# Two graph attention layers, causal self-attention and sparse mixture-of-experts on 625 nodes

A Trainium2 kernel in raw Bass, and a series of changes to it. Each change is traced through the code, then its result is given.

The kernel is one program per engine, ordered only by semaphores, with T = 5 tiles of 125 nodes and D = 768. PE makes numbered PSUM items in plan order, counts them in `made`, and reuses `SLOTS = 4` slots of two banks: `free` holds item i until item i - 4 has been emptied by the scalar engine or DVE. In the attention block `Wv`, `Wq` and `Wk` are each loaded into a staging area, and the scalar engine writes the float16 high half (`w_high`) before DVE writes the low half (`w_low`). PE then multiplies high and low halves in three products per chunk. Pool handles the normalisation roots, the epilogue scaling, the zero fills and the mask, and slots of `area` are reused from stage to stage.

## The inputs

The reference program's inputs, by name, type and shape:

~~~text
x: float32 [625, 768]
src: int32 [20000]
dst: int32 [20000]
L0_gnn_W1: float32 [768, 1024]
L0_gnn_a_src1: float32 [4, 256]
L0_gnn_a_dst1: float32 [4, 256]
L0_gnn_b1: float32 [1024]
L0_gnn_g1: float32 [1024]
L0_gnn_be1: float32 [1024]
L0_gnn_Wr1: float32 [768, 1024]
L0_gnn_br1: float32 [1024]
L0_gnn_W2: float32 [1024, 768]
L0_gnn_a_src2: float32 [1, 768]
L0_gnn_a_dst2: float32 [1, 768]
L0_gnn_b2: float32 [768]
L0_gnn_g2: float32 [768]
L0_gnn_be2: float32 [768]
L0_gnn_Wr2: float32 [1024, 768]
L0_gnn_br2: float32 [768]
L0_ffn_ln1_g: float32 [768]
L0_ffn_ln1_b: float32 [768]
L0_ffn_ln2_g: float32 [768]
L0_ffn_ln2_b: float32 [768]
L0_ffn_Wq: float32 [12, 768, 64]
L0_ffn_Wk: float32 [12, 768, 64]
L0_ffn_Wv: float32 [12, 768, 64]
L0_ffn_Wp: float32 [768, 768]
L0_ffn_bp: float32 [768]
L0_ffn_Wg: float32 [768, 8]
L0_ffn_W1: float32 [8, 768, 3072]
L0_ffn_b1: float32 [8, 3072]
L0_ffn_W2: float32 [8, 3072, 768]
L0_ffn_b2: float32 [8, 768]
~~~

## The kernel

This version passes the check below. Parts that the changes do not touch are left out, as marked.

~~~python
from contextlib import ExitStack
import concourse.bass as bass
from concourse import mybir
F32, F16, I32, U32 = mybir.dt.float32, mybir.dt.float16, mybir.dt.int32, mybir.dt.uint32
ACT = mybir.ActivationFunctionType
ALU = mybir.AluOpType
AX_X = mybir.AxisListType.X
BIG = 1e30
BANK = 512
SLOT = 2 * BANK
SLOTS = 4
def item_plan(T, HEADS, FH, FC):
    plan = [(("edges",), "D"), (("bounds",), "D")]
    plan += [(("x0T", t), "AD"[t % 2]) for t in range(T)]
    for t in range(T):
        plan += [(("xl1", t), "A"), (("count", t), "D")]
    for layer, heads in ((1, HEADS), (2, 1)):
        if layer == 2:
            for t in range(T + 1):
                if t < T:
                    plan.append((("h1T", t), "D"))
                if t >= 1:
# ... lines 23 to 60 left out
def gnn_moe_kernel(nc, x, src, dst, g_W1, g_as1, g_ad1, g_b1, g_g1, g_be1, g_Wr1, g_br1, g_W2, g_as2, g_ad2,
                   g_b2, g_g2, g_be2, g_Wr2, g_br2, ln1_g, ln1_b, ln2_g, ln2_b, Wq, Wk, Wv, Wp, bp, Wg,
                   W1, b1, W2, b2, out):
    N, D = x.shape
    NE = src.shape[0]
    P = 125
    T = N // P
    HEADS, HID = g_as1.shape
    HC = HEADS * HID
    FH, _, HS = Wq.shape
    E, _, DF = W1.shape
    KD, KH = D // 128, HC // 128
    FC = FH * HS // 128
    G, J = 40, NE // (40 * P)
    assert T * P == N and G * J * P == NE and FC * 128 == FH * HS and HS == 64
    SCALE = float(D) ** -0.5
    EPS = 1e-5
    PP, NP = P + 1, N + 1
    C, CW = 6, DF // 6
    CK = CW // 128
    assert CW == BANK and C % 2 == 0
    BR = 128
    NB = T + E - 1
# ... lines 84 to 89 left out
    hs_dram = nc.dram_tensor("sorted_tokens", [(NB + 2) * BR, D], F32, kind="Internal").ap()
    ys_dram = nc.dram_tensor("sorted_results", [(NB + 2) * BR, D], F32, kind="Internal").ap()
    with ExitStack() as ctx:
        def sem(name):
            return ctx.enter_context(nc.semaphore(name))
        SW = 6144
        area = ctx.enter_context(nc.sbuf_tensor("area", [128, 6 * SW], F32))
        TW, XW, CWD = KH * (N + 1), T * D, T * N
        low = ctx.enter_context(nc.sbuf_tensor("low", [128, TW + 2 * XW + CWD], F32))
        psum = ctx.enter_context(nc.psum_tensor("psum", [128, SLOTS * SLOT], F32))
        def A(slot, at, n, parts=128):
            return area[0:parts, slot * SW + at:slot * SW + at + n]
        def v3(ap, a):
            return ap.rearrange("p (a b) -> p a b", a=a)
        T_ = low[:, 0:TW]
        X_ = low[0:P, TW:TW + XW]
        S_ = low[0:P, TW + XW:TW + 2 * XW]
        C_ = low[0:P, TW + 2 * XW:TW + 2 * XW + CWD]
# ... lines 108 to 115 left out
        def parts(slot, n):
            return [A(slot, q * n // 2, n // 2).bitcast(F16) for q in range(2)]
        SCALE_UP = 64.0
        staged = A(5, 0, KH * D)
        w2_parts, wr2_parts = parts(0, KH * D), parts(1, KH * D)
        row_a = [A(2, 0, HC, P), A(2, HC, HC, P)]
        AHEAD_G = 4
# ... lines 123 to 138 left out
        row_a2 = [A(2, 4096, D, P), A(2, 4096 + D, D, P)]
        wv_parts, wq_parts, wk_parts, wp_parts = (parts(s, KD * D) for s in (0, 4, 1, 1))
        wk_staged = A(3, 0, KD * D)
        hT_raw = [A(2, T * D + q * KD * P, KD * P) for q in range(2)]
        wp_staged = [A(4, 2 * T * 128, KD * D // 2), A(0, T * D, KD * D // 2)]
        hT = OT = [v3(T_[:, q * KD * (N + 1) // 2:(q + 1) * KD * (N + 1) // 2].bitcast(F16), KD) for q in range(2)]
        QW, KW = T * PP // 2, FC * NP // 2
# ... lines 146 to 148 left out
        QT = [[v3(q_places[2 * h + part].bitcast(F16), T) for part in range(2)] for h in range(FH)]
        KT = [v3(A(3, part * KW, KW).bitcast(F16), FC) for part in range(2)]
        Vt = [v3(A(2, part * T * D // 2, T * D // 2, P).bitcast(F16), T) for part in range(2)]
        O = v3(A(0, 0, T * D, P), T)
# ... lines 153 to 156 left out
        ROWS = 5
# ... lines 158 to 167 left out
        RING = 4
# ... lines 169 to 174 left out
        def carve(n):
            at_t[0] += n
            assert at_t[0] <= 4400
            return T_[:, at_t[0] - n:at_t[0]]
# ... lines 179 to 182 left out
        UNITS = [(w, c, q) for s in range(1, C + 2) for w, c in ((1, s - 1), (2, s - 2)) if 0 <= c < C
                 for q in range(2)]
        U = len(UNITS)
# ... lines 186 to 188 left out
        def unit_parts(u):
            w, c, q = UNITS[u]
            n = (KD if w == 1 else CK) // 2
            return [part[:, q * n:(q + 1) * n, :] for part in (w1_s if w == 1 else w2_s)[c]]
        def raw_view(u):
            return v3(raw[u % RING], (KD if UNITS[u][0] == 1 else CK) // 2)
        smalls = ctx.enter_context(nc.sbuf_tensor("smalls", [128, 528], F32))
        carved = [0]
        def small(parts, *shape, dt=F32):
            n = 1
            for k in shape:
                n *= k
            v = smalls[0:parts, carved[0]:carved[0] + n]
            carved[0] += n
            assert carved[0] <= 528
            if dt is not F32:
                v = v.bitcast(dt)
            return v3(v, shape[0]) if len(shape) == 2 else v
# ... lines 207 to 223 left out
        def scratch(parts, *shape):
            n = shape[0] * (shape[1] if len(shape) == 2 else 1)
            v = A(2, at2[0], n, parts)
            at2[0] += n
            assert at2[0] <= SW
            return v3(v, shape[0]) if len(shape) == 2 else v
# ... lines 230 to 242 left out
        w1g_in, wr1g_in, w2g_in, wr2g_in = sem("w1g_in"), sem("wr1g_in"), sem("w2g_in"), sem("wr2g_in")
        wq_in, wk_in, wv_in, wp_in, late_in = sem("wq_in"), sem("wk_in"), sem("wv_in"), sem("wp_in"), sem("late_in")
        consts = sem("consts")
        made = sem("made")
# ... lines 247 to 263 left out
        weights_split = sem("weights_split")
        w_high, w_low = sem("w_high"), sem("w_low")
        h1_high, hT_high, hT_low, OT_high = sem("h1_high"), sem("hT_high"), sem("hT_low"), sem("OT_high")
        inverted = sem("inverted")
# ... lines 268 to 280 left out
        def place(name, n=SLOT, parts=128):
            s = item[name] % SLOTS
            return psum[0:parts, s * SLOT:s * SLOT + n]
        def free(pe, name):
            if item[name] >= SLOTS:
                who, n = emptied[item[name] - SLOTS]
                pe.wait_ge(act_emptied if who == "A" else dve_emptied, n)
        def done(eng, name):
            eng.wait_ge(made, item[name] + 1)
        def was_emptied(eng, name):
            who, n = emptied[item[name]]
            eng.wait_ge(act_emptied if who == "A" else dve_emptied, n)
        def tview(name, k, n, parts=128):
            return v3(place(name, k * 128, parts), k)[:, :, 0:n]
        def bcast(row, parts):
            return bass.AP(tensor=row.tensor, offset=row.offset, ap=[[0, parts], [1, row.shape[0]]])
        def spread(ap, shape, keep):
            steps = [[0, shape[1]], [0, shape[2]]]
            steps[keep - 1] = [1, shape[keep]]
            return bass.AP(tensor=ap.tensor, offset=ap.offset, ap=[[ap.ap[0][0], shape[0]], *steps])
        PARTS = ((0, 0), (0, 1), (1, 0))
        POOL_UNITS = [u for u in range(U) if u % 3 == 2]
        def wait_split(eng, a, u, back_=0):
            mine = POOL_UNITS if u in POOL_UNITS else [k for k in range(U) if k not in POOL_UNITS]
            eng.wait_ge(pool_low_ok if u in POOL_UNITS else dve_low_ok,
                        a * len(mine) + (1 + back_) * len(mine) + mine.index(u) + 1)
        def wait_chunk(eng, a, w, c):
            wait_split(eng, a, unit_of[w, c, 1])
            if (unit_of[w, c, 1] in POOL_UNITS) != (unit_of[w, c, 0] in POOL_UNITS):
                wait_split(eng, a, unit_of[w, c, 0])
        HALVES = (slice(0, 64), slice(64, 128))
        AHEAD, PER_STEP = 3, U // (C + 2)
        assert U % (C + 2) == 0
        def slice_(convert, a, b, k):
            for u in range(k * PER_STEP, (k + 1) * PER_STEP):
                convert(a, b, u)
        def expert_blocks(eng, convert, first_tokens, block_steps):
# ... lines 318 to 321 left out
            with eng.Fori(0, blocks) as b:
# ... lines 323 to 326 left out
                SPLIT = C + 2 - AHEAD
# ... lines 328 to 343 left out
        def _(sp):
# ... lines 345 to 358 left out
            done(sp, ("count", T - 1))
            sp.dma_start(v3(staged, KH), g_W2.rearrange("(k p) n -> p k n", p=128)).then_inc(w2g_in, 16)
            sp.wait_ge(epi_c, T)
            for n, a in (("br2", g_br2), ("b2", g_b2), ("g2", g_g2), ("be2", g_be2)):
# ... lines 363 to 365 left out
            done(sp, ("h1T", T - 1))
            sp.dma_start(v3(staged, KH), g_Wr2.rearrange("(k p) n -> p k n", p=128)).then_inc(wr2g_in, 16)
            def load_heads(whole, W, signal):
                for k in range(KD):
                    sp.dma_start(v3(whole, KD)[:, k, :].rearrange("p (h s) -> p h s", h=FH),
                                 W[:, k * 128:(k + 1) * 128, :].rearrange("h p s -> p h s")).then_inc(signal, 16)
            sp.wait_ge(weights_split, 2)
            load_heads(staged[:, 0:KD * D], Wv, wv_in)
            done(sp, ("agg", 2, T - 1))
            for t in range(T):
                sp.dma_start(total[:, t, :], x[t * P:(t + 1) * P, :]).then_inc(x2_in, 16)
            sp.wait_ge(w_low, 1)
            load_heads(staged[:, 0:KD * D], Wq, wq_in)
            sp.wait_ge(epi_b, 2 * T)
            load_heads(wk_staged, Wk, wk_in)
            done(sp, ("KT", FC - 1))
            for q, half_ in enumerate(wp_staged):
# ... lines 383 to 411 left out
        def _(pool):
            n = [0]
            def link(ins):
                n[0] += 1
                ins.then_inc(pstep, 1)
                pool.wait_ge(pstep, n[0])
# ... lines 418 to 421 left out
            link(pool.memset(zero16, 0.0))
            link(pool.memset(half, -0.5))
            link(pool.memset(big, BIG))
            link(pool.iota(iota16[:, 0:N], pattern=[[1, N]], base=0, channel_multiplier=0,
                           allow_small_or_imprecise_dtypes=True))
            link(pool.iota(first_node, pattern=[[P, T]], base=0, channel_multiplier=0,
                           allow_small_or_imprecise_dtypes=True))
            link(pool.iota(g_i[:, 0:1], pattern=[[1, 1]], base=1, channel_multiplier=1,
                           allow_small_or_imprecise_dtypes=True))
            pool.iota(g_i[:, 1:2], pattern=[[1, 1]], base=G, channel_multiplier=-1,
                      allow_small_or_imprecise_dtypes=True).then_inc(consts, 1)
            zeros = zero16.bitcast(F32)
            zsrc = bass.AP(tensor=zeros.tensor, offset=zeros.offset, ap=[[zeros.ap[0][0], 128], [0, NB + 2], [1, 256]])
            for rows in (hs_dram, ys_dram):
                for c in range(0, D, 256):
                    pool.dma_start(rows.rearrange("(q p) n -> p q n", p=BR)[:, :, c:c + 256],
                                   zsrc).then_inc(padded, 16)
            norms = [0]
            def inverse_root(t0, t1):
                norms[0] += 1
                pool.wait_ge(var_ok, norms[0])
                link(pool.tensor_scalar(rstd[:, t0:t1], mv[:, t0:t1, 1], EPS, None, ALU.add))
                pool.tensor_tensor(rstd[:, t0:t1], rstd[:, t0:t1], half[:, t0:t1], ALU.pow).then_inc(rstd_ok, 1)
            inverse_root(0, T)
            def split(loaded, n, whole, high_low):
                pool.wait_ge(loaded, n)
                link(pool.tensor_scalar(whole, whole, SCALE_UP, None, ALU.mult))
                link(pool.tensor_copy(high_low[0], whole))
                pool.tensor_tensor(high_low[1], whole, high_low[0], ALU.subtract).then_inc(weights_split, 1)
            done(pool, ("xl1", T - 1))
            split(w2g_in, 16, staged, w2_parts)
            inverse_root(0, T)
            pool.wait_ge(rows1_in, 64)
            for t in range(T):
                pool.wait_ge(epi_a, t + 1)
                link(pool.tensor_tensor(agg1[:, t, :], agg1[:, t, :], row1["g1"], ALU.mult))
                pool.tensor_tensor(agg1[:, t, :], agg1[:, t, :], row1["be1"], ALU.add).then_inc(epi_b, 1)
            split(wr2g_in, 16, staged, wr2_parts)
            pool.wait_ge(rows2_in, 64)
            link(pool.tensor_tensor(row2["be2"], row2["be2"], row2["br2"], ALU.add))
            inverse_root(0, T)
            for t in range(T + 1):
                if t < T:
                    pool.wait_ge(epi_a, T + t + 1)
                    link(pool.tensor_tensor(agg2[:, t, :], agg2[:, t, :], row2["g2"], ALU.mult))
                    pool.tensor_tensor(agg2[:, t, :], agg2[:, t, :], row2["be2"], ALU.add).then_inc(epi_b, 1)
                if t >= 1:
                    inverse_root(t - 1, t)
                    inverse_root(t - 1, t)
            pool.wait_ge(w_low, 2)
            link(pool.memset(A(5, 0, 19 * QW), 0.0))
            link(pool.memset(A(4, KD * D, 4 * QW), 0.0))
            pool.memset(q_places[-1], 0.0).then_inc(zeroed, 1)
            pool.wait_ge(w_low, 3)
            link(pool.memset(causal, 0.0))
            link(pool.affine_select(out=causal[:, N - P:N], in_=causal[:, N - P:N], compare_op=ALU.is_ge, fill=-BIG,
                                    base=0, pattern=[[-1, P]], channel_multiplier=1))
            pool.wait_ge(hT_low, T)
            link(pool.memset(ones16, 1.0))
            link(pool.memset(before, 1.0))
            link(pool.affine_select(out=before, in_=before, compare_op=ALU.is_gt, fill=0.0,
                                    base=0, pattern=[[1, P]], channel_multiplier=-1))
            link(pool.memset(zero8, 0.0))
            link(pool.iota(block_no, pattern=[[1, NB]], base=0, channel_multiplier=0, allow_small_or_imprecise_dtypes=True))
            link(pool.iota(iota8, pattern=[[1, E]], base=0, channel_multiplier=0, allow_small_or_imprecise_dtypes=True))
            pool.iota(desc8, pattern=[[-1, E]], base=E, channel_multiplier=0,
                      allow_small_or_imprecise_dtypes=True).then_inc(consts, 1)
            for q in range(2):
                rows = slice(q * KD * D // 2, (q + 1) * KD * D // 2)
                split(wp_in, 32, wp_staged[q], [part[:, rows] for part in wp_parts])
            done(pool, ("OT", 0))
            pool.memset(A(2, 0, T * 64 + D), 0.0).then_inc(zeroed, 1)
            for t in range(T):
                inverse_root(t, t + 1)
            pool.wait_ge(padded, 32 * (D // 256))
            pool.wait_ge(ln_done["n2"], T)
            pool.wait_ge(routed, 1)
            for t in range(T):
                pool.indirect_dma_start(hs_dram, bass.IndirectOffsetOnAxis(ap=pos_i[:, t:t + 1], axis=0),
                                        n2[:, t, :], None).then_inc(scattered, 16)
            pool.wait_ge(scattered, 16 * T)
            pool.sem_inc(pool_low_ok, len(POOL_UNITS))
            blocks = pool.value_load(nblocks[0:1, 0:1], min_val=1, max_val=NB)
            with pool.Fori(0, blocks) as b:
                a = pool.value_load(tab[0:1, 1, bass.ds(b, 1)], min_val=0, max_val=E - 1)
                is_first = pool.value_load(tab[0:1, 2, bass.ds(b, 1)], min_val=0, max_val=1)
                with pool.If(is_first > 0):
                    for u in POOL_UNITS:
                        high_, low_ = unit_parts(u)
                        pool.wait_ge(high_ok, a * U + (u + 1))
                        pool.tensor_tensor(low_, raw_view(u), high_, ALU.subtract).then_inc(pool_low_ok, 1)
            pool.wait_ge(all_stored, 1)
            for t in range(T):
                pool.indirect_dma_start(back[t], None, ys_dram,
                                        bass.IndirectOffsetOnAxis(ap=pos_i[:, t:t + 1], axis=0)).then_inc(gathered[t], 16)
        @block.scalar
        def _(act):
            last = [-1]
            def emptied_by(name, ins):
                assert plan[item[name]][1] == "A" and item[name] > last[0]
                last[0] = item[name]
                ins.then_inc(act_emptied, 1)
            def copy(name, dst, src):
                done(act, name)
                emptied_by(name, act.activation(dst, src, ACT.Copy))
            for t in range(T):
# ... lines 528 to 530 left out
            def no_edge(d):
                act.wait_ge(counted, d + 1)
                act.activation(absent[:, d, :], counts[:, d, :], ACT.Relu, scale=-BIG, bias=big).then_inc(absent_ok, 1)
# ... lines 534 to 547 left out
                    act.activation(oh_src[:, bass.ds(i % AHEAD_G * (J * NP) + (J - 1) * NP, N)], distance[:, 0:N],
                                   ACT.Relu, scale=-1.0, bias=ones[0:P, 0:1]).then_inc(src_act_ready[d], 1)
                copy(("xl1", d), xl1[:, d, :], place(("xl1", d), HC, P))
                if d >= 1:
                    no_edge(d - 1)
            no_edge(T - 1)
            def xl2_copy(t):
                done(act, ("xl2", t))
                emptied_by(("xl2", t), act.activation(xl2[:, t, :], place(("xl2", t), D, P), ACT.Copy, scale=1.0 / SCALE_UP))
            for layer, heads in ((1, HEADS), (2, 1)):
                if layer == 2:
                    for t in range(T):
                        done(act, ("h1T", t))
                        act.activation(h1T[0][:, :, t * P:(t + 1) * P], tview(("h1T", t), KH, P), ACT.Copy).then_inc(h1_high, 1)
                        if t >= 1:
                            xl2_copy(t - 1)
                    xl2_copy(T - 1)
                n, before_ = heads * T, 0 if layer == 1 else HEADS * T
                for i in range(n + 2):
                    g = before_ + i
                    def probT_copy():
                        if i >= 4:
                            done(act, ("agg", layer, i - 4))
                        copy(("probT", layer, i - 2), probT[i % 2], tview(("probT", layer, i - 2), T, P, P))
                    def source_row(h):
                        copy(("src_row", layer, h), src_row[h % 2], place(("src_row", layer, h), N, P))
                    if i < n:
                        h, t = divmod(i, T)
                        if i == 0:
                            source_row(0)
                        if t == 0:
                            was_emptied(act, ("src_row", layer, h))
                        if i >= 4:
                            done(act, ("probT", layer, i - 4))
                        act.activation(zbuf[g % 4], src_row[h % 2], ACT.Identity, scale=-1.0,
                                       bias=a_dst[:, t, h:h + 1]).then_inc(pair_ok, 1)
                    if 1 <= i <= n:
                        act.wait_ge(neg_ok, g)
                        act.activation(zbuf[(g - 1) % 4], zbuf[(g - 1) % 4], ACT.Exp, scale=-1.0,
                                       bias=negm[:, (g - 1) % 4:(g - 1) % 4 + 1]).then_inc(exp_ok, 1)
                    if i >= 2:
                        probT_copy()
                    if i % T == T - 2 and i // T + 1 < heads:
                        source_row(i // T + 1)
            def V_high(t):
                done(act, ("V", t))
                act.activation(Vt[0][:, t, :], place(("V", t), D, P), ACT.Copy, scale=1.0 / SCALE_UP).then_inc(part_high, 1)
            def weights_high(loaded, whole, high_low):
                act.wait_ge(loaded, 16 * KD)
                act.activation(high_low[0], whole, ACT.Copy, scale=SCALE_UP).then_inc(w_high, 1)
            done(act, ("agg", 2, T - 1))
            weights_high(wv_in, staged[:, 0:KD * D], wv_parts)
            act.wait_ge(small_in, 80)
            for t in range(T):
                if t == 2:
                    weights_high(wq_in, staged[:, 0:KD * D], wq_parts)
                done(act, ("hT", t))
                if t >= 2:
                    act.wait_ge(hT_low, t - 1)
                raw_ = v3(hT_raw[t % 2], KD)
                for k in range(KD):
                    ins = act.activation(raw_[:, k, :], tview(("hT", t), KD, P)[:, k, :],
                                         ACT.Identity, scale=cols[:, 0, k:k + 1], bias=cols[:, 1, k:k + 1])
                emptied_by(("hT", t), ins)
                was_emptied(act, ("hT", t))
                act.activation(hT[0][:, :, t * P:(t + 1) * P], raw_, ACT.Copy).then_inc(hT_high, 1)
                if t >= 1:
                    V_high(t - 1)
            V_high(T - 1)
            act.wait_ge(zeroed, 1)
            for c in range(FC):
                if c == 1:
                    weights_high(wk_in, wk_staged, wk_parts)
                done(act, ("QT", c))
                for q, rows in enumerate(HALVES):
                    ins = act.activation(QT[2 * c + q][0][rows, :, 0:P], v3(place(("QT", c), N), T)[rows], ACT.Copy,
                                         scale=1.0 / SCALE_UP)
                ins.then_inc(part_high, 1)
            for c in range(FC):
                done(act, ("KT", c))
                act.activation(KT[0][:, c, 0:N], place(("KT", c), N), ACT.Copy, scale=1.0 / SCALE_UP).then_inc(part_high, 1)
            n = T * FH
            for i in range(n + 3):
                if 2 <= i < n + 2:
                    if i >= 4:
                        done(act, ("pv", i - 4))
                    k = (i - 2) // FH + 1
                    done(act, ("attT", i - 2))
                    act.activation(attT[i % 2][0][:, 0:k, 0:P], tview(("attT", i - 2), k, P, P),
                                   ACT.Copy).then_inc(part_high, 1)
                if i < n:
                    was_emptied(act, ("score", i))
                    if i >= 4:
                        was_emptied(act, ("pv", i - 4))
                    w = (i // FH + 1) * P
                    act.activation(abuf[i % ROWS][:, 0:w], abuf[i % ROWS][:, 0:w], ACT.Exp, scale=-1.0,
                                   bias=negm[:, i % 4:i % 4 + 1],
                                   accum_out=rsum[:, i % 4:i % 4 + 1]).then_inc(sc_exp, 1)
            for t in range(T):
                done(act, ("OT", t))
                act.activation(OT[0][:, :, t * P:(t + 1) * P], tview(("OT", t), KD, P), ACT.Copy).then_inc(OT_high, 1)
            copy(("b1T",), v3(b1T, 2), v3(place(("b1T",), 256), 2)[:, :, 0:96])
            act.wait_ge(zeroed, 2)
            act.activation(b2_parts[0][0:E], b2_s, ACT.Copy).then_inc(b2_high, 1)
            for t in range(T):
                done(act, ("h2T", t))
                for k in range(KD):
                    ins = act.activation(h2T[:, k, t * P:(t + 1) * P], tview(("h2T", t), KD, P)[:, k, :],
                                         ACT.Identity, scale=cols[:, 2, k:k + 1], bias=cols[:, 3, k:k + 1])
                emptied_by(("h2T", t), ins)
                if t >= 1:
                    copy(("gate", t - 1), lg[:, t - 1, :], place(("gate", t - 1), E, P))
            copy(("gate", T - 1), lg[:, T - 1, :], place(("gate", T - 1), E, P))
            act.wait_ge(routed, 1)
            act.sem_inc(hid_cp, 2)
            act.sem_inc(y_cp, 1)
            def high_part(a, b, u):
                w, c, q = UNITS[u]
                if c == C - 1:
                    act.wait_ge(scattered, 16 * T)
                if c == 2:
                    done(act, ("b2sum", T - 1))
                act.wait_ge(raw_in[u % RING], a * (U // RING * 16) + (u // RING + 1) * 16)
                act.wait_ge(hid_mm if w == 1 else hid_used, b * C + (c + 1))
                act.activation(unit_parts(u)[0], raw_view(u), ACT.Copy).then_inc(high_ok, 1)
            def tokens_high(b):
                act.wait_ge(turned_ok, b + 1)
                act.wait_ge(hid_mm, b * C + C)
                act.activation(ht[0], turned, ACT.Copy).then_inc(hthi_ok, 1)
# ... lines 677 to 700 left out
            def first_tokens(b):
                tokens_high(b)
                act.wait_ge(ht_ok, b + 1)
                act.dma_start(xt, hs_dram[BR:2 * BR, :]).then_inc(xt_in, 16)
# ... lines 705 to 711 left out
        def _(dve):
            n = [0]
            def link(ins):
                n[0] += 1
                ins.then_inc(step, 1)
                dve.wait_ge(step, n[0])
            last = [-1]
            def emptied_by(name, ins):
                assert plan[item[name]][1] == "D" and item[name] > last[0]
                last[0] = item[name]
                ins.then_inc(dve_emptied, 1)
            norms = [0]
            def variance(view, width, t0=0, t1=T):
                for t in range(t0, t1):
                    for q in range(2):
                        ins = dve.bn_stats(stats[:, t, 6 * q:6 * q + 6], view[:, t, q * width // 2:(q + 1) * width // 2])
                link(ins)
                for t in range(t0, t1):
                    ins = dve.bn_aggr(mv[:, t, :], stats[:, t, :])
                ins.then_inc(var_ok, 1)
                norms[0] += 1
                dve.wait_ge(rstd_ok, norms[0])
            def normal(out_, in_, t):
                return dve.tensor_scalar(out_, in_, mv[:, t, 0:1], rstd[:, t:t + 1], ALU.subtract, ALU.mult)
# ... lines 736 to 769 left out
            def attention_values(layer, t, heads, width, xl, rows):
                was_emptied(dve, (f"xl{layer}", t))
                for h in range(heads):
                    for q, (row, a, sign) in enumerate(zip(rows, (a_src, a_dst), (1.0, -1.0))):
                        junk = TW + (2 * h + q) * width
                        ins = dve.tensor_tensor_reduce(low[0:P, junk:junk + width], xl[:, t, h * width:(h + 1) * width],
                                                       row[:, h * width:(h + 1) * width], sign, 0.0, ALU.mult,
                                                       ALU.add, a[:, t, h:h + 1])
                link(ins)
# ... lines 779 to 799 left out
            def source_diagonals(layer, h):
                if (layer, h) != (1, 0):
                    done(dve, ("src_row", *((layer, h - 1) if h else (1, HEADS - 1))))
                for t in range(T):
                    ins = dve.tensor_scalar(diag_src[:, t * P:(t + 1) * P], ident[0:P, 0:P], a_src[:, t, h:h + 1],
                                            None, ALU.mult)
                ins.then_inc(row_ok, 1)
# ... lines 807 to 825 left out
                    if 2 <= i < n_ + 2:
                        dve.wait_ge(prob_ok, g - 1)
                        q = slice((g - 2) % 4, (g - 2) % 4 + 1)
                        dve.reciprocal(rinv[:, q], rsum[:, q]).then_inc(inverted, 1)
                    if i >= 3:
                        dve.wait_ge(inverted, g - 2)
                        h, t = divmod(i - 3, T)
                        q = slice((g - 3) % 4, (g - 3) % 4 + 1)
                        done(dve, ("agg", layer, i - 3))
                        emptied_by(("agg", layer, i - 3), dve.scalar_tensor_tensor(
                            out=agg[:, t, h * width:(h + 1) * width], in0=place(("agg", layer, i - 3), width, P),
                            scalar=rinv[:, q], in1=bias_row[:, h * width:(h + 1) * width], op0=ALU.mult, op1=ALU.add))
                was_emptied(dve, ("agg", layer, n_ - 1))
            dve.wait_ge(padded, 32 * (D // 256))
            dve.wait_ge(rows1_in, 64)
            dve.wait_ge(absent_ok, T)
            graph_attention(1, HEADS, HID, agg1, row1["b1"])
            variance(agg1, HC)
            for t in range(T):
                normal(agg1[:, t, :], agg1[:, t, :], t).then_inc(epi_a, 1)
            for t in range(T):
                done(dve, ("res1", t))
                emptied_by(("res1", t), dve.tensor_tensor(res1[:, t, :], place(("res1", t), HC, P), row1["br1"], ALU.add))
                dve.wait_ge(epi_b, t + 1)
                was_emptied(dve, ("res1", t))
                dve.scalar_tensor_tensor(out=res1[:, t, :], in0=agg1[:, t, :], scalar=0.0, in1=res1[:, t, :],
                                         op0=ALU.max, op1=ALU.add).then_inc(epi_c, 1)
            for t in range(T):
                columns = slice(t * P, (t + 1) * P)
                dve.wait_ge(h1_high, t + 1)
                emptied_by(("h1T", t), dve.tensor_tensor(h1T[1][:, :, columns], tview(("h1T", t), KH, P),
                                                         h1T[0][:, :, columns], ALU.subtract))
            dve.wait_ge(arows2_in, 32)
            for t in range(T):
                attention_values(2, t, 1, D, xl2, row_a2)
            dve.wait_ge(rows2_in, 64)
            graph_attention(2, 1, D, agg2, row2["b2"])
            variance(agg2, D)
            for t in range(T):
                normal(agg2[:, t, :], agg2[:, t, :], t).then_inc(epi_a, 1)
            def weights_low(n, whole, high_low):
                dve.wait_ge(w_high, n)
                dve.scalar_tensor_tensor(out=high_low[1], in0=whole, scalar=SCALE_UP, in1=high_low[0], op0=ALU.mult,
                                         op1=ALU.subtract).then_inc(w_low, 1)
            def hT_lows(t):
                dve.wait_ge(hT_high, t + 1)
                columns = slice(t * P, (t + 1) * P)
                dve.tensor_tensor(hT[1][:, :, columns], v3(hT_raw[t % 2], KD), hT[0][:, :, columns],
                                  ALU.subtract).then_inc(hT_low, 1)
            weights_low(1, staged[:, 0:KD * D], wv_parts)
            dve.wait_ge(x2_in, 16 * T)
            for t in range(T):
                done(dve, ("res2", t))
                emptied_by(("res2", t), dve.scalar_tensor_tensor(
                    out=total[:, t, :], in0=place(("res2", t), D, P), scalar=1.0 / SCALE_UP, in1=total[:, t, :],
                    op0=ALU.mult, op1=ALU.add))
                dve.wait_ge(epi_b, T + t + 1)
                was_emptied(dve, ("res2", t))
                link(dve.tensor_tensor(total[:, t, :], agg2[:, t, :], total[:, t, :], ALU.add))
                variance(total, D, t, t + 1)
                link(normal(tok[:, t, :], total[:, t, :], t))
                variance(tok, D, t, t + 1)
                if t >= 4:
                    done(dve, ("hT", t - 4))
                normal(n1[t % 4], tok[:, t, :], t).then_inc(ln_done["n1"], 1)
                if t >= 2:
                    hT_lows(t - 2)
            def V_low(t):
                dve.wait_ge(part_high, t + 1)
                emptied_by(("V", t), dve.scalar_tensor_tensor(
                    out=Vt[1][:, t, :], in0=place(("V", t), D, P), scalar=1.0 / SCALE_UP, in1=Vt[0][:, t, :],
                    op0=ALU.mult, op1=ALU.subtract))
            hT_lows(T - 2)
            for t in range(T):
                V_low(t)
                if t == 1:
                    hT_lows(T - 1)
                    weights_low(2, staged[:, 0:KD * D], wq_parts)
            for c in range(FC):
                if c == 1:
                    weights_low(3, wk_staged, wk_parts)
                dve.wait_ge(part_high, T + c + 1)
                for q, rows in enumerate(HALVES):
                    hi_, lo_ = QT[2 * c + q]
                    ins = dve.scalar_tensor_tensor(
                        out=lo_[rows, :, 0:P], in0=v3(place(("QT", c), N), T)[rows], scalar=1.0 / SCALE_UP,
                        in1=hi_[rows, :, 0:P], op0=ALU.mult, op1=ALU.subtract)
                emptied_by(("QT", c), ins)
            for c in range(FC):
                dve.wait_ge(part_high, T + FC + c + 1)
                emptied_by(("KT", c), dve.scalar_tensor_tensor(
                    out=KT[1][:, c, 0:N], in0=place(("KT", c), N), scalar=1.0 / SCALE_UP, in1=KT[0][:, c, 0:N],
                    op0=ALU.mult, op1=ALU.subtract))
            dve.wait_ge(consts, 2)
            n_ = T * FH
            for i in range(n_ + 3):
                if i < n_:
                    w = (i // FH + 1) * P
                    done(dve, ("score", i))
                    if i >= ROWS:
                        done(dve, ("attT", i - ROWS))
                    emptied_by(("score", i), dve.tensor_tensor_reduce(
                        abuf[i % ROWS][:, 0:w], place(("score", i), w, P), causal[:, N - w:N], -SCALE, 3e38,
                        ALU.add, ALU.min, negm[:, i % 4:i % 4 + 1]))
                if 2 <= i < n_ + 2:
                    if i >= 4:
                        done(dve, ("pv", i - 4))
                    k = (i - 2) // FH + 1
                    hi_, lo_ = attT[i % 2]
                    dve.wait_ge(part_high, 2 * FC + T + i - 1)
                    emptied_by(("attT", i - 2), dve.tensor_tensor(lo_[:, 0:k, 0:P], tview(("attT", i - 2), k, P, P),
                                                                  hi_[:, 0:k, 0:P], ALU.subtract))
                if 2 <= i < n_ + 2:
                    q = slice((i - 2) % 4, (i - 2) % 4 + 1)
                    dve.wait_ge(sc_exp, i - 1)
                    dve.reciprocal(rinv[:, q], rsum[:, q]).then_inc(inverted, 1)
                if i >= 3:
                    t, h = divmod(i - 3, FH)
                    q = slice((i - 3) % 4, (i - 3) % 4 + 1)
                    dve.wait_ge(inverted, (HEADS + 1) * T + i - 2)
                    done(dve, ("pv", i - 3))
                    emptied_by(("pv", i - 3), dve.tensor_scalar(O[:, t, h * HS:(h + 1) * HS],
                                                                place(("pv", i - 3), HS, P), rinv[:, q], None, ALU.mult))
            for t in range(T):
                columns = slice(t * P, (t + 1) * P)
                dve.wait_ge(OT_high, t + 1)
                emptied_by(("OT", t), dve.tensor_tensor(OT[1][:, :, columns], tview(("OT", t), KD, P),
                                                        OT[0][:, :, columns], ALU.subtract))
            dve.wait_ge(b2_high, 1)
            link(dve.tensor_tensor(b2_parts[1][0:E], b2_s, b2_parts[0][0:E], ALU.subtract))
            dve.wait_ge(late_in, 48)
            for t in range(T):
                done(dve, ("proj", t))
# ... lines 959 to 967 left out
            def by_token(ap):
                return bass.AP(tensor=ap.tensor, offset=ap.offset, ap=[ap.ap[0], [1, T], [0, E]])
# ... lines 970 to 994 left out
            def over(ap, keep):
                return spread(ap, (1, NB, E), keep)
# ... lines 997 to 1017 left out
            def low_part(a, b, u):
                if u not in POOL_UNITS:
                    high_, low_ = unit_parts(u)
                    dve.wait_ge(high_ok, a * U + (u + 1))
                    dve.tensor_tensor(low_, raw_view(u), high_, ALU.subtract).then_inc(dve_low_ok, 1)
            def turn_in(b):
                dve.wait_ge(xt_used, b + 1)
                for k in range(KD):
                    ins = dve.tensor_scalar(turned[:, k, :], psum[:, 6 * BANK + k * BR:6 * BANK + (k + 1) * BR],
                                            cols[:, 2, k:k + 1], cols[:, 3, k:k + 1], ALU.mult, ALU.add)
                ins.then_inc(turned_ok, 1)
            def tokens_low(b):
                dve.wait_ge(hthi_ok, b + 1)
                dve.tensor_tensor(ht[1], turned, ht[0], ALU.subtract).then_inc(ht_ok, 1)
            def first_tokens(b):
                turn_in(b)
                tokens_low(b)
# ... lines 1035 to 1059 left out
        def _(pe):
            def turn(name, k, tile):
                free(pe, name)
                w = tile.shape[-1] // k
                parts = tile.shape[0]
                for q in range(k):
                    ins = pe.transpose(place(name)[0:w, q * 128:q * 128 + parts], tile[:, q * w:(q + 1) * w],
                                       ident[0:parts, 0:parts])
                ins.then_inc(made, 1)
# ... lines 1069 to 1137 left out
            def by_h1(name, t, high_low):
                product((name, t), 3 * KH, lambda k: h1T[PARTS[k % 3][0]][:, k // 3, t * P:(t + 1) * P],
                        lambda k: v3(high_low[PARTS[k % 3][1]], KH)[:, k // 3, :], D, P)
# ... lines 1141 to 1149 left out
            for t in range(T):
                by_h1("res2", t, wr2_parts)
            pe.wait_ge(w_low, 1)
            for t in range(T + 1):
                if t < T:
# ... lines 1155 to 1160 left out
            def turned_product(name, c, high_low):
                product((name, c), 3 * KD,
                        lambda k: v3(high_low[PARTS[k % 3][0]], KD)[:, k // 3, c * 128:(c + 1) * 128],
                        lambda k: hT[PARTS[k % 3][1]][:, k // 3, 0:N], N, 128)
            pe.wait_ge(w_low, 2)
            for c in range(FC):
                turned_product("QT", c, wq_parts)
            pe.wait_ge(w_low, 3)
            for c in range(FC):
                turned_product("KT", c, wk_parts)
            was_emptied(pe, ("QT", FC - 1))
            was_emptied(pe, ("KT", FC - 1))
# ... lines 1173 to 1229 left out
            def turn_tokens(b):
                pe.wait_ge(xt_in, b * 16 + 16)
                for k in range(KD):
                    ins = pe.transpose(psum[:, 6 * BANK + k * BR:6 * BANK + (k + 1) * BR],
                                       xt[:, k * 128:(k + 1) * 128], ident)
                ins.then_inc(xt_used, 1)
# ... lines 1236 to 1249 left out
                def turn_hidden(c):
                    pe.wait_ge(hid_cp, b * C + (c + 3))
                    pe.wait_ge(hid_relu, b * C + (c + 1))
                    for j in range(CK):
                        ins = pe.transpose(psum[:, (2 + c % 2) * BANK + j * BR:(2 + c % 2) * BANK + (j + 1) * BR],
                                           hid[c % 2][:, j * 128:(j + 1) * 128], ident)
                    ins.then_inc(hid_tr, 1)
# ... lines 1257 to 1279 left out
_INS = ['x', 'src', 'dst', 'L0_gnn_W1', 'L0_gnn_a_src1', 'L0_gnn_a_dst1', 'L0_gnn_b1', 'L0_gnn_g1', 'L0_gnn_be1',
# ... lines 1281 to 1284 left out
_OUTS = [((625, 768), 'float32')]
def kernel(**inputs):
# ... lines 1287 to 1292 left out
    for name in _INS:
        a = _np.ascontiguousarray(inputs[name])
        arrays[f"in_{name}_dram"] = a
        args.append(nc.dram_tensor(f"in_{name}_dram", a.shape, _mybir.dt.from_np(a.dtype), kind="ExternalInput").ap())
    for i, (shape, dtype) in enumerate(_OUTS):
        dt = _mybir.dt.from_np(_np.dtype(dtype))
        args.append(nc.dram_tensor(f"out_{i}_dram", shape, dt, kind="ExternalOutput").ap())
# ... lines 1300 to 1304 left out
~~~

## The check

Each version is built for the chip and then run in the instruction-level simulator with its race detector on. The run must end, and the outputs must be finite and agree with the reference within bounds. A version can fail by a data race (a PSUM bank conflict among them), a semaphore race, a deadlock, NaN or inf, wrong values, a read of memory that it has not written, or a refusal by the build. The simulator fills memory that was never written with NaN and refuses most reads of bytes that still belong to an earlier tile.

## Change 1, to the kernel above

This one passes the check and is taken as given; some later changes start from it.

~~~diff
--- before.py
+++ after.py
@@ -471,8 +471,8 @@
             pool.wait_ge(w_low, 2)
             link(pool.memset(A(5, 0, 19 * QW), 0.0))
             link(pool.memset(A(4, KD * D, 4 * QW), 0.0))
+            pool.wait_ge(w_low, 3)
             pool.memset(q_places[-1], 0.0).then_inc(zeroed, 1)
-            pool.wait_ge(w_low, 3)
             link(pool.memset(causal, 0.0))
             link(pool.affine_select(out=causal[:, N - P:N], in_=causal[:, N - P:N], compare_op=ALU.is_ge, fill=-BIG,
                                     base=0, pattern=[[-1, P]], channel_multiplier=1))
@@ -597,10 +597,9 @@
                 act.activation(high_low[0], whole, ACT.Copy, scale=SCALE_UP).then_inc(w_high, 1)
             done(act, ("agg", 2, T - 1))
             weights_high(wv_in, staged[:, 0:KD * D], wv_parts)
+            weights_high(wq_in, staged[:, 0:KD * D], wq_parts)
             act.wait_ge(small_in, 80)
             for t in range(T):
-                if t == 2:
-                    weights_high(wq_in, staged[:, 0:KD * D], wq_parts)
                 done(act, ("hT", t))
                 if t >= 2:
                     act.wait_ge(hT_low, t - 1)
@@ -613,11 +612,12 @@
                 act.activation(hT[0][:, :, t * P:(t + 1) * P], raw_, ACT.Copy).then_inc(hT_high, 1)
                 if t >= 1:
                     V_high(t - 1)
+                if t == 2:
+                    done(act, ("res2", T - 1))
+                    weights_high(wk_in, wk_staged, wk_parts)
             V_high(T - 1)
             act.wait_ge(zeroed, 1)
             for c in range(FC):
-                if c == 1:
-                    weights_high(wk_in, wk_staged, wk_parts)
                 done(act, ("QT", c))
                 for q, rows in enumerate(HALVES):
                     ins = act.activation(QT[2 * c + q][0][rows, :, 0:P], v3(place(("QT", c), N), T)[rows], ACT.Copy,
@@ -875,6 +875,8 @@
             weights_low(1, staged[:, 0:KD * D], wv_parts)
             dve.wait_ge(x2_in, 16 * T)
             for t in range(T):
+                if t == 1:
+                    weights_low(2, staged[:, 0:KD * D], wq_parts)
                 done(dve, ("res2", t))
                 emptied_by(("res2", t), dve.scalar_tensor_tensor(
                     out=total[:, t, :], in0=place(("res2", t), D, P), scalar=1.0 / SCALE_UP, in1=total[:, t, :],
@@ -898,12 +900,11 @@
             hT_lows(T - 2)
             for t in range(T):
                 V_low(t)
-                if t == 1:
+                if t == 0:
                     hT_lows(T - 1)
-                    weights_low(2, staged[:, 0:KD * D], wq_parts)
+                if t == 2:
+                    weights_low(3, wk_staged, wk_parts)
             for c in range(FC):
-                if c == 1:
-                    weights_low(3, wk_staged, wk_parts)
                 dve.wait_ge(part_high, T + c + 1)
                 for q, rows in enumerate(HALVES):
                     hi_, lo_ = QT[2 * c + q]
~~~

## Change 2, to the kernel above

~~~diff
--- before.py
+++ after.py
@@ -613,6 +613,9 @@
                 act.activation(hT[0][:, :, t * P:(t + 1) * P], raw_, ACT.Copy).then_inc(hT_high, 1)
                 if t >= 1:
                     V_high(t - 1)
+                if t == 2:
+                    done(act, ("res2", T - 1))
+                    weights_high(wk_in, wk_staged, wk_parts)
             V_high(T - 1)
             act.wait_ge(zeroed, 1)
             for c in range(FC):
~~~

The change adds a `weights_high` call for `wk_parts` at `t == 2` of the `hT` loop, after a wait on `("res2", T - 1)`, and keeps the call at `c == 1`. Two things are to be checked: whether the `w_high` wait in `weights_low(3, ...)` orders its read of `wk_parts[0]` against every write of it, and whether `wk_staged` holds `Wk` until its last read.

On the scalar engine `w_high` counts `Wv` 1, `Wq` 2, then `Wk` twice: 3 at the end of step `t == 2` and 4 at `c == 1`. Both `Wk` calls write `wk_parts[0]`. DVE's `weights_low(3, wk_staged, wk_parts)` waits for `w_high` 3, which the first call already gives. DVE's previous wait on the scalar engine is `part_high` T + 1 = 6, raised by the `QT` 0 copies, ahead of the second call. Nothing orders DVE's read of `wk_parts[0]` as `in1` against the second write, so the two race. Both writes carry the same values while `wk_staged` is intact, but the check fails a version for the missing order alone.

`wk_staged` holds a second fault. Pool's `pool.wait_ge(w_low, 3)` stands ahead of the memset of `causal`, whose place is in lines left out; since `wk_parts` is still needed by `KT`, the wait points to the staging words as that place. That count no longer covers the scalar engine's second read. The memset needs `w_low` 3, which DVE raises by finishing the racing read, so that read is met first.

Verdict: it fails with a data race.

Result: the version failed with a data race.

~~~text
RaceCondition: Single-core race (core 0)
READ(area) without proper synchronization with prior op WRITE(area) which is Activation instruction #237, but this READ is only synchronized with Activation instructions through #236.
Prior Instruction I-1279 : ACT Activation wait:S[wk_in]>=96 out=[dt.float16@area_set+12288:[[73728, 128], [1, 4608]]] in=[dt.float32@area_set+18432:[[36864, 128], [1, 4608]], 0, 64, 0] func=ActivationFunctionType.Copy  update:S[w_high]++1
[cut]
~~~

## Change 3, on top of change 1

~~~diff
--- before.py
+++ after.py
@@ -890,18 +890,16 @@
                 if t >= 4:
                     done(dve, ("hT", t - 4))
                 normal(n1[t % 4], tok[:, t, :], t).then_inc(ln_done["n1"], 1)
-                if t >= 2:
-                    hT_lows(t - 2)
+                if t >= 1:
+                    hT_lows(t - 1)
             def V_low(t):
                 dve.wait_ge(part_high, t + 1)
                 emptied_by(("V", t), dve.scalar_tensor_tensor(
                     out=Vt[1][:, t, :], in0=place(("V", t), D, P), scalar=1.0 / SCALE_UP, in1=Vt[0][:, t, :],
                     op0=ALU.mult, op1=ALU.subtract))
-            hT_lows(T - 2)
+            hT_lows(T - 1)
             for t in range(T):
                 V_low(t)
-                if t == 0:
-                    hT_lows(T - 1)
                 if t == 2:
                     weights_low(3, wk_staged, wk_parts)
             for c in range(FC):
~~~

The change makes the vector engine call `hT_lows(t - 1)` from `t == 1` of the `res2` loop, one step earlier than before, and `hT_lows(T - 1)` ahead of the `V_low` loop. Two things are to be checked: whether each `hT_high` wait can be met without a PSUM slot that a later `res2` step empties, and whether each `hT_raw` buffer is rewritten only after its `hT_lows` read.

PE makes `res2` 0 to 4; then its loop `for t in range(T + 1):` turns `hT` t and makes `V` one step behind, matching the scalar engine's `V_high(t - 1)`. With `SLOTS = 4`, `hT` 0 reuses the slot of `res2` 1, `hT` 1 that of `res2` 2, `V` 0 that of `res2` 3, and `hT` 2 that of `res2` 4. DVE empties `res2` t at the start of step t, so `hT_lows(0)` in step 1 and `hT_lows(1)` in step 2 can be met.

In step 3, `hT_lows(2)` waits for `hT_high` 3. The scalar engine raises it after `done(act, ("hT", 2))`. PE's `free` holds `hT` 2 until `("res2", 4)` is emptied, and DVE empties that only in step 4, behind the wait it is standing in. The circle is DVE, scalar engine, PE, DVE.

The `hT_raw` place is kept: from step 2 on, `act.wait_ge(hT_low, t - 1)` covers `hT_lows(t - 2)`, the last reader of buffer `t % 2`. The deadlock remains.

Verdict: it deadlocks.

Result: the version deadlocked.

~~~text
DeadlockException: Deadlock detected!
simulate(): machine quiescent with 25 timeline(s) still parked — deadlock:
  core 0 I-111: parked on SemWait { wait: SyncWait { sync_type: semaphore, id: 118, ant_name: Some("made"), wait_mode: sem_ge_imm, wait_value: Some(114), wait_reg: None }, receive_overhead_ns: 0 }
  core 0 I-1234: parked on SemWait { wait: SyncWait { sync_type: semaphore, id: 118, ant_name: Some("made"), wait_mode: sem_ge_imm, wait_value: Some(96), wait_reg: None }, receive_overhead_ns: 4 }
  core 0 I-3253: parked on SemWait { wait: SyncWait { sync_type: semaphore, id: 170, ant_name: Some("hT_high"), wait_mode: sem_ge_imm, wait_value: Some(3), wait_reg: None }, receive_overhead_ns: 7 }
[cut]
~~~

## Change 4, on top of change 1

~~~diff
--- before.py
+++ after.py
@@ -618,6 +618,8 @@
             V_high(T - 1)
             act.wait_ge(zeroed, 1)
             for c in range(FC):
+                if c == 1:
+                    weights_high(wk_in, wk_staged, wk_parts)
                 done(act, ("QT", c))
                 for q, rows in enumerate(HALVES):
                     ins = act.activation(QT[2 * c + q][0][rows, :, 0:P], v3(place(("QT", c), N), T)[rows], ACT.Copy,
~~~

The change adds a second `weights_high` call for `wk_parts` at `c == 1` of the scalar engine's `QT` loop, keeping the one at `t == 2` of the `hT` loop. Two things are to be checked: whether `wk_staged` still holds `Wk`, with no other writer active, when the second call reads it, and whether the second write of `wk_parts[0]` is ordered before the `KT` products that read it.

The first call raises `w_high` to 3, DVE's `weights_low(3, wk_staged, wk_parts)` reads `wk_staged` and raises `w_low` to 3, and Pool passes `pool.wait_ge(w_low, 3)`. That split is done with `wk_staged` but not with `wk_parts`, which the `KT` products still read, so the wait points to staging words as the place of `causal`, which is defined in lines left out. Pool issues the memset of `q_places[-1]`, which raises `zeroed` to 1, and then `link(pool.memset(causal, 0.0))`.

The scalar engine passes `act.wait_ge(zeroed, 1)`, copies `QT` 0 and at `c == 1` reads all `KD * D` = 4608 words of `wk_staged` again. Its `wk_in` wait was met long before. `zeroed` 1 covers Pool's work up to the memset ahead of `causal` and no further, so this read and the `causal` memset have no order: a data race, and zeros can enter `wk_parts[0]`.

The second place holds. `KT` 0 is four items after `QT` 2, so `free` needs `QT` 2 emptied by DVE, behind `part_high` 8, which the scalar engine raises after the second write.

Verdict: it fails with a data race.

Result: the version failed with a data race.

~~~text
RaceCondition: Single-core race (core 0)
READ(area) without proper synchronization with prior op WRITE(area) which is Pool instruction #78, but this READ is only synchronized with Pool instructions through #77.
Prior Instruction I-527 :  PL Memset out=[dt.float32@area_set+22188:[[36864, 125], [1, 625]]] mode=Const constant=0  update:S[pstep]++1
Current Instruction I-1279 : ACT Activation wait:S[wk_in]>=96 out=[dt.float16@area_set+12288:[[73728, 128], [1, 4608]]] in=[dt.float32@area_set+18432:[[36864, 128], [1, 4608]], 0, 64, 0] func=ActivationFunctionType.Copy  update:S[w_high]++1
~~~
